# A change to a kernel

A Trainium2 kernel in raw Bass. Each change is traced through the code before it is run; then its result is given, and at the end why.

## The inputs

From the reference program:

~~~python
kernel_name = 'mk_early_fusion_embed_d1_tok_img768_r4_368948'
~~~

The reference program's inputs, by name, type and shape:

~~~text
x: float32 [4, 3, 224, 224]
x_txt: int32 [4, 512]
L0_tok_W: float32 [192, 768]
L0_tok_b: float32 [192]
L0_txt_basin_coords: float32 [32000, 64]
L0_txt_proj_w: float32 [192, 64]
L0_txt_norm_w: float32 [192]
L0_attn_time_decay: float32 [192]
L0_attn_time_first: float32 [192]
L0_attn_time_mix_k: float32 [1, 1, 192]
L0_attn_time_mix_v: float32 [1, 1, 192]
L0_attn_time_mix_r: float32 [1, 1, 192]
L0_attn_Wk: float32 [192, 192]
L0_attn_Wv: float32 [192, 192]
L0_attn_Wr: float32 [192, 192]
L0_attn_Wo: float32 [192, 192]
L0_ffn_Wg: float32 [192, 8]
L0_ffn_W1: float32 [8, 192, 384]
L0_ffn_b1: float32 [8, 384]
L0_ffn_W2: float32 [8, 384, 192]
L0_ffn_b2: float32 [8, 192]
~~~

## The kernel

This version passes the check below. Parts that the changes do not touch are left out, as marked.

~~~python
import concourse.bass as bass
from concourse import mybir
from contextlib import ExitStack
B, CH, HW, PATCH = 4, 3, 224, 16
D, PD, BASIN, VOCAB = 192, CH * PATCH * PATCH, 64, 32000
NP_, NT = (HW // PATCH) ** 2, 512
T = NP_ + NT
E, H = 8, 384
DA, DB = 128, D - 128
PAIR = 2
ROUNDS = B // PAIR
KP, KH, MOVE = PD // 128, H // 128, T // 2
TILES = [(0, NP_ // 2), (NP_ // 2, NP_ // 2)] + [(NP_ + 128 * j, 128) for j in range(NT // 128)]
NTILE = len(TILES)
NIMG = NP_ // 2
K = 2
EXP_TILES = -(-PAIR * T // 128)
SLOT_TILES = (K * PAIR * T + E * 127) // 128
SLOTS = SLOT_TILES * ROUNDS * 128
EPS, LN_EPS, RMS_EPS, MAXNORM = 1e-15, 1e-5, 1e-8, 1.0 - 0.004
ZMAX = 1.0 - 1e-7
def build(nc, xp, tokw, tokb, ids, basin, projt, normw, chan, attwa, attwb,
          w1a, w1b, w2, b2, wga, wgb, out, slot_x, slot_y):
    fp32, i32, u32 = mybir.dt.float32, mybir.dt.int32, mybir.dt.uint32
    ALU, ACT, AX = mybir.AluOpType, mybir.ActivationFunctionType, mybir.AxisListType
    ctx = ExitStack()
    with ctx:
        def sb(name, shape, dt=fp32):
            return ctx.enter_context(nc.sbuf_tensor(name, shape, dt))
        def sem(name):
            return ctx.enter_context(nc.semaphore(name))
        ident = sb("ident", [128, 128])
        ones = sb("ones", [128, 1])
        eiota = sb("eiota", [128, E])
        tokw_s = sb("tokw_s", [128, KP, D])
        tokb_s = sb("tokb_s", [128, D])
        normw_s = sb("normw_s", [128, D])
        projt_s = sb("projt_s", [BASIN, D])
        chan_s = sb("chan_s", [128, 5, 2])
        unmix = sb("unmix", [128, 5, 2])
        attwa_s = sb("attwa_s", [128, 4, D])
# ... lines 42 to 58 left out
        rin = sb("rin", [128, PAIR * 4])
        carry, carryp = sb("carry", [1, 1]), sb("carryp", [1, 2])
        h = sb("h", [128, B * NTILE, D])
        nrm2 = sb("nrm2", [128, PAIR * NTILE, D])
# ... lines 63 to 65 left out
        x3 = sb("x3", [128, 3, T + 1])
        xm = sb("xm", [128, 3, 3, T])
        zb = sb("zb", [128, 2, T])
        kvr = sb("kvr", [128, 3, 3, T])
        kvrf = kvr[:].rearrange("p m l t -> p (m l t)")
        NPX = KP * PAIR * NP_
        xsq, xp_s = (kvrf[:, n * NPX:(n + 1) * NPX].rearrange("p (k c) -> p k c", k=KP) for n in range(2))
        osc = sb("osc", [128, T + 1])
        psc = sb("psc", [128, T + 1])
        qsc = sb("qsc", [128, T + 1])
        dif = sb("dif", [128, 4, T])
        ex = sb("ex", [128, 4, T])
        exf = ex[:].rearrange("p s t -> p (s t)")
        emb = exf[:, 0:PAIR * 4 * D].rearrange("p (j d) -> p j d", d=D)
        rowt = exf[0:BASIN, PAIR * 4 * D:PAIR * 4 * (D + 128)].rearrange("p (j n) -> p j n", n=128)
        nrm = exf[:, 0:PAIR * NTILE * D].rearrange("p (n d) -> p n d", d=D)
        bv = sb("bv", [128, T])
        num = sb("num", [128, T])
        scr, scra = num[:, 0:D], num[:, D:2 * D]
        nu2 = sb("nu2", [128, T])
        den = sb("den", [128, T])
        ys = kvr[:, 0]
        na, nb, gatet = xm[:, 0, 0:PAIR, :], xm[0:DB, 1, 0:PAIR, :], xm[0:E, 2, 0:PAIR, :]
        sc = sb("sc", [128, PAIR * NTILE, E])
        m8 = sb("m8", [128, PAIR * NTILE, 8])
        i8 = sb("i8", [128, PAIR * NTILE, 8], u32)
        ixf = sb("ixf", [128, PAIR * NTILE, 2])
        pr = sb("pr", [128, 4, PAIR * NTILE])
        oh = sb("oh", [128, K, E, PAIR * NTILE])
        ohw = sb("ohw", [128, K, E, PAIR * NTILE])
        gate = sb("gate", [128, PAIR * NTILE, E])
        vmask = sb("vmask", [128, PAIR * NTILE])
        before = sb("before", [128, 128])
# ... lines 99 to 113 left out
        posg = sb("posg", [128, ROUNDS, K * PAIR * NTILE], u32)
        diff = dif[:].rearrange("p s t -> p (s t)")
        def pair_of(start, width):
            return [diff[:, start + n * width:start + (n + 1) * width] for n in range(2)]
        xin, hid, xta, xtb, hidt, yo = (pair_of(a, w) for a, w in
                                        ((0, D), (384, H), (1152, 128), (1408, 128), (1664, H), (2432, D)))
        NYG = K * PAIR * NTILE
        yg = [f[:, 0:NYG * D].rearrange("p (n d) -> p n d", d=D)
              for f in (xm[:].rearrange("p m l t -> p (m l t)"), kvrf)]
        NZ = SLOT_TILES * ROUNDS // 4
        zeros = xm[:].rearrange("p m l t -> p (m l t)")[:, 0:NZ * D]
        bank = [ctx.enter_context(nc.psum_tensor(f"bank{n}", [128, 512], fp32)) for n in range(8)]
        ids_in, emb_w_in, att_w_in, ffn_w_in = sem("ids_in"), sem("emb_w_in"), sem("att_w_in"), sem("ffn_w_in")
        xp_in, rows_in, out_done = sem("xp_in"), sem("rows_in"), sem("out_done")
        pool_c, vec_c, idc_ready = sem("pool_c"), sem("vec_c"), sem("idc_ready")
        vec = sem("vec")
        xsq_ready, img_mm, img_sb, img_S = sem("xsq_ready"), sem("img_mm"), sem("img_sb"), sem("img_S")
        a_act, a_vec = sem("a_act"), sem("a_vec")
        rowr_ready, rowt_mm, rowt_ready = sem("rowr_ready"), sem("rowt_mm"), sem("rowt_ready")
        emb_mm, emb_sb, ss_ready, rms_ready = sem("emb_mm"), sem("emb_sb"), sem("ss_ready"), sem("rms_ready")
        var_ready, std_ready, nrm_ready = sem("var_ready"), sem("std_ready"), sem("nrm_ready")
        tr_mm, tr_done = sem("tr_mm"), sem("tr_done")
        z_ready, z_used, xm_ready, kvr_mm, kvr_ready = (sem("z_ready"), sem("z_used"), sem("xm_ready"),
                                                        sem("kvr_mm"), sem("kvr_ready"))
        dif_ready, clip_ready, ex_ready, t2_ready, ys_ready = (sem("dif_ready"), sem("clip_ready"),
                                                               sem("ex_ready"), sem("t2_ready"), sem("ys_ready"))
        o_mm, o_added = sem("o_mm"), sem("o_added")
        gate_mm, gap_ready, e2_ready, gate_ready = sem("gate_mm"), sem("gap_ready"), sem("e2_ready"), sem("gate_ready")
        gt_mm, gt_ready, bias_mm, bias_added = sem("gt_mm"), sem("gt_ready"), sem("bias_mm"), sem("bias_added")
        zeros_set, zeros_in, mask_ready, rank_mm = sem("zeros_set"), sem("zeros_in"), sem("mask_ready"), sem("rank_mm")
        pos_ready, scattered, emap_ready = sem("pos_ready"), sem("scattered"), sem("emap_ready")
        x_in = [sem("x_in0"), sem("x_in1")]
        y_out = [sem("y_out0"), sem("y_out1")]
        xt_mm, xt_ready, up_mm, hid_ready = sem("xt_mm"), sem("xt_ready"), sem("up_mm"), sem("hid_ready")
        ht_mm, ht_ready, down_mm, yo_ready = sem("ht_mm"), sem("ht_ready"), sem("down_mm"), sem("yo_ready")
        y_added = sem("y_added")
        posg_ready, gathered, h_final = sem("posg_ready"), [sem("gathered0"), sem("gathered1")], sem("h_final")
        IMG_T = [(b * NTILE + t, b * NP_ + t * NIMG) for b in range(PAIR) for t in range(2)]
        TXT_T = [b * NTILE + 2 + j for b in range(PAIR) for j in range(4)]
        ALL_T = [(b, t, *TILES[t]) for b in range(PAIR) for t in range(NTILE)]
        TRG = [(b, t0, t1, TILES[t0][0], sum(TILES[t][1] for t in range(t0, t1)))
               for b in range(PAIR) for t0, t1 in ((0, 4), (4, 6))]
        LN = 2
        NG = 2 * len(TRG)
        NKVR = 3 * 3 * 2
        NSLOT = ROUNDS * SLOT_TILES
        NALL = PAIR * NTILE
        VEC = 107
        block = ctx.enter_context(nc.Block())
        def hr(i, g, p):
            return h[0:p, bass.ds(i * NALL + g, 1), :].rearrange("p o d -> p (o d)")
        def cleared(n):
            return slot_x[n * NZ * 128:(n + 1) * NZ * 128, :].rearrange("(p j) d -> p (j d)", p=128)
        @block.sync
        def _(sp):
            sp.dma_start(ids_s[:], ids).then_inc(ids_in, 16)
            for dst, src in ((tokw_s, tokw), (tokb_s, tokb.partition_broadcast(128)),
                             (normw_s, normw.partition_broadcast(128)), (projt_s, projt)):
                sp.dma_start(dst[:], src).then_inc(emb_w_in, 16)
            for dst, src in ((chan_s, chan), (attwa_s, attwa), (attwb_s, attwb)):
                sp.dma_start(dst[:], src).then_inc(att_w_in, 16)
            for dst, src in ((w1a_s, w1a), (w1b_s, w1b), (w2_s, w2), (b2_s, b2), (wga_s, wga), (wgb_s, wgb)):
                sp.dma_start(dst[:], src).then_inc(ffn_w_in, 16)
            sp.wait_ge(zeros_set, 1)
            for n in range(3):
                sp.dma_start(cleared(n), zeros).then_inc(zeros_in, 16)
            def load(s, par):
                sp.dma_start(xin[par], slot_x[bass.ds(s * 128, 128), :]).then_inc(x_in[par], 16)
            def store(s, par):
                sp.wait_ge(yo_ready, s + 1)
                sp.dma_start(slot_y[bass.ds(s * 128, 128), :], yo[par]).then_inc(y_out[par], 16)
            sp.wait_ge(scattered, 16 + 16 * NYG)
            sp.wait_ge(ys_ready, ROUNDS * 3)
            load(0, 0)
            load(1, 1)
# ... lines 189 to 191 left out
            def rows_and_answers(lo, hi):
                with sp.Fori(lo // 2, hi // 2) as q:
                    for par in range(2):
                        s = q * 2 + par
                        sp.wait_ge(xt_mm, s - 1)
                        load(s, par)
                        store(s - 4, par)
# ... lines 199 to 203 left out
            with sp.Fori(0, ROUNDS) as i:
                sp.wait_ge(h_final, i + 1)
                for b in range(PAIR):
                    for kind in (slice(0, 2), slice(2, NTILE)):
                        t0, p = TILES[kind][0]
                        n = len(TILES[kind])
                        dst = out[bass.ds(i * PAIR + b, 1), t0:t0 + n * p, :].rearrange("o (t p) d -> p (o t) d", p=p)
                        sp.dma_start(dst, h[0:p, bass.ds(i * NALL + b * NTILE + kind.start, n), :]).then_inc(out_done, 16)
            sp.wait_ge(out_done, 16 * 2 * PAIR * ROUNDS)
        @block.gpsimd
        def _(pool):
            nc.gpsimd.memset(ones[:], 1.0).then_inc(pool_c, 1)
            nc.gpsimd.memset(ident[:], 0.0).then_inc(pool_c, 1)
            nc.gpsimd.iota(eiota[:], [[1, E]], base=0, channel_multiplier=0,
                           allow_small_or_imprecise_dtypes=True).then_inc(pool_c, 1)
            pool.wait_ge(pool_c, 3)
            nc.gpsimd.affine_select(out=ident[:], in_=ident[:], compare_op=ALU.not_equal, fill=1.0, base=0,
                                    pattern=[[-1, 128]], channel_multiplier=1).then_inc(pool_c, 1)
            nc.gpsimd.memset(zeros, 0.0).then_inc(zeros_set, 1)
            pool.wait_ge(idc_ready, 1)
            for j in range(B * 4):
                nc.gpsimd.indirect_dma_start(
                    out=rows[:, j, :], out_offset=None, in_=basin,
                    in_offset=bass.IndirectOffsetOnAxis(ap=idc[:, j:j + 1], axis=0)).then_inc(rows_in, 16)
            pool.wait_ge(zeros_set, 1)
            pool.dma_start(cleared(3), zeros).then_inc(scattered, 16)
            nc.gpsimd.memset(all1[:], 1.0).then_inc(pool_c, 1)
            nc.gpsimd.memset(vmask[:], 1.0).then_inc(pool_c, 1)
            nc.gpsimd.iota(thr[:], [[128, EXP_TILES]], base=0, channel_multiplier=0,
                           allow_small_or_imprecise_dtypes=True).then_inc(pool_c, 1)
            nc.gpsimd.iota(siota[:], [[1, SLOT_TILES]], base=0, channel_multiplier=0,
                           allow_small_or_imprecise_dtypes=True).then_inc(pool_c, 1)
            pool.wait_ge(pool_c, 8)
            nc.gpsimd.affine_select(out=before[:], in_=all1[:], compare_op=ALU.is_gt, fill=0.0, base=0,
                                    pattern=[[1, 128]], channel_multiplier=-1).then_inc(pool_c, 1)
            for b in range(PAIR):
                cols = vmask[:, b * NTILE:b * NTILE + 2]
                nc.gpsimd.affine_select(out=cols, in_=cols, compare_op=ALU.is_gt, fill=0.0, base=NIMG,
                                        pattern=[[0, 2]], channel_multiplier=-1).then_inc(pool_c, 1)
            with pool.Fori(0, ROUNDS) as i:
                for l in range(3):
                    g = i * 3 + l
                    pool.wait_ge(dif_ready, g + 1)
                    nc.gpsimd.tensor_tensor(carryp[:, 0:1], ones[0:1, :], ones[0:1, :], op=ALU.mult)
                    for s in range(2):
                        nc.gpsimd.tensor_scalar(dif[:, 2 + s, :], dif[:, s, :], 3e38, 0.0, op0=ALU.min, op1=ALU.max)\
                            .then_inc(clip_ready, 1)
                    for s in range(2):
                        nc.gpsimd.tensor_scalar(dif[:, s, :], dif[:, s, :], 0.0, -3e38, op0=ALU.min, op1=ALU.max)\
                            .then_inc(clip_ready, 1)
                    pool.wait_ge(ex_ready, g * 4 + 4)
                    nc.gpsimd.tensor_tensor(nu2[:], ex[:, 3, :], kvr[:, 1, l, :], op=ALU.mult).then_inc(t2_ready, 1)
                pool.wait_ge(zeros_in, 16 * 3)
                pool.wait_ge(scattered, 16)
                pool.wait_ge(pos_ready, i + 1)
                nc.gpsimd.tensor_tensor(carryp[:, 1:2], ones[0:1, :], ones[0:1, :], op=ALU.mult)
                for n, (b, t, off, p) in enumerate(ALL_T):
                    for k in range(K):
                        c = k * NALL + n
                        nc.gpsimd.indirect_dma_start(
                            out=slot_x, out_offset=bass.IndirectOffsetOnAxis(ap=pos[0:p, c:c + 1], axis=0),
                            in_=nrm2[0:p, n, :], in_offset=None).then_inc(scattered, 16)
            for i in range(ROUNDS):
                pool.wait_ge(posg_ready, 1)
                for par in range(2):
                    pool.wait_ge(y_out[par], 16 * SLOT_TILES // 2 * (i + 1))
                for n, (b, t, off, p) in enumerate(ALL_T):
                    for k in range(K):
                        c = k * NALL + n
                        nc.gpsimd.indirect_dma_start(
                            out=yg[i][0:p, c, :], out_offset=None, in_=slot_y[0:(i + 1) * SLOT_TILES * 128, :],
                            in_offset=bass.IndirectOffsetOnAxis(ap=posg[0:p, i, c:c + 1], axis=0))\
                            .then_inc(gathered[i], 16)
        @block.scalar
        def _(act):
            with act.Fori(0, ROUNDS) as i:
# ... lines 280 to 294 left out
                act.wait_ge(a_vec, i * 4 + 3)
                nc.scalar.activation(st[:, 10, :], st[:, 9, :], ACT.Tanh, scale=0.5).then_inc(a_act, 1)
                for q in range(4):
                    act.wait_ge(a_vec, i * 4 + 4)
# ... lines 299 to 304 left out
                for g in range(2):
                    act.wait_ge(rowt_mm, i * 2 + g + 1)
                    nc.scalar.activation(rowt[:, 4 * g:4 * g + 4, :], bank[2 + g][0:BASIN, :].rearrange(
                        "p (j n) -> p j n", j=4), ACT.Copy).then_inc(rowt_ready, 1)
                for j in range(PAIR * 4):
                    act.wait_ge(emb_sb, i * 4 + j // 2 + 1)
# ... lines 311 to 314 left out
                act.wait_ge(ss_ready, (i + 1) * PAIR * 4)
                nc.scalar.activation(rin[:], ss[:], ACT.Sqrt, scale=1.0 / D, bias=eps_s[:, 1:2]).then_inc(rms_ready, 1)
                def layer_norm(n, dst):
                    act.wait_ge(var_ready, i * LN + n + 1)
                    nc.scalar.activation(rstd[:], mv[:, :, 1], ACT.Sqrt, bias=eps_s[:, 0:1]).then_inc(std_ready, 1)
                    for g in range(NG):
                        act.wait_ge(tr_mm, (i * LN + n) * NG + g + 1)
                        b, _, _, c0, cn = TRG[g // 2]
                        src = bank[g][0:DA if g % 2 == 0 else DB, 0:cn]
                        nc.scalar.activation(dst(b, g % 2, c0, cn), src, ACT.Copy).then_inc(tr_done, 1)
                layer_norm(0, lambda b, part, c0, cn:
                           x3[:, b, 1 + c0:1 + c0 + cn] if part == 0 else
                           x3[DB * b:DB * b + DB, 2, 1 + c0:1 + c0 + cn])
                act.wait_ge(tr_done, (i * LN + 1) * NG)
                act.wait_ge(att_w_in, 16 * 3)
                for m in range(3):
                    for l in range(3):
                        n = m * 3 + l
                        act.wait_ge(vec_c, 3)
                        if n >= 2:
                            act.wait_ge(xm_ready, i * 9 + n - 1)
                        nc.scalar.activation(zb[:, n % 2, :], x3[:, l, 0:T], ACT.Copy,
                                             scale=unmix[:, 2 + m, l // 2:l // 2 + 1]).then_inc(z_ready, 1)
                for n in range(NKVR):
                    m, l, half = n // 6, n // 2 % 3, n % 2
                    act.wait_ge(kvr_mm, i * NKVR + n + 1)
                    nc.scalar.activation(kvr[:, m, l, half * MOVE:half * MOVE + MOVE], bank[n % 8][:, 0:MOVE],
                                         ACT.Exp if m == 2 else ACT.Copy,
                                         scale=-1.0 if m == 2 else 1.0).then_inc(kvr_ready, 1)
                for l in range(3):
                    g = i * 3 + l
                    for s, (src, sign) in enumerate(((2, -1.0), (3, -1.0), (0, 1.0), (1, 1.0))):
                        act.wait_ge(clip_ready, g * 4 + s + 1)
                        nc.scalar.activation(ex[:, EXI[s], :], dif[:, src, :], ACT.Exp, scale=sign).then_inc(ex_ready, 1)
                layer_norm(1, lambda b, part, c0, cn: (na if part == 0 else nb)[:, b, c0:c0 + cn])
                act.wait_ge(gap_ready, i + 1)
                nc.scalar.activation(pr[:, 1, :], pr[:, 0, :], ACT.Exp).then_inc(e2_ready, 1)
                for g in range(len(TRG)):
                    act.wait_ge(gt_mm, i * len(TRG) + g + 1)
                    b, _, _, c0, cn = TRG[g]
                    nc.scalar.activation(gatet[:, b, c0:c0 + cn], bank[g][0:E, 0:cn], ACT.Copy).then_inc(gt_ready, 1)
            def gelu(s, par, first=False):
                act.wait_ge(up_mm, s + 1)
                if not first:
                    act.wait_ge(ht_mm, s - 1)
                nc.scalar.activation(hid[par], bank[2 + par][:, 0:H], ACT.Gelu).then_inc(hid_ready, 1)
            def answer(s, par, first=False):
                act.wait_ge(down_mm, s + 1)
                if not first:
                    act.wait_ge(y_out[par], y_stored(s, par))
                nc.scalar.activation(yo[par], bank[6 + par][:, 0:D], ACT.Copy).then_inc(yo_ready, 1)
            def y_stored(s, par):
                return s * 8 - 8 * par
# ... lines 368 to 381 left out
        def _(pe):
            pe.wait_ge(pool_c, 4)
            pe.wait_ge(emb_w_in, 16 * 4)
            with pe.Fori(0, ROUNDS) as i:
                pe.wait_ge(xp_in, 16 * i + 16)
                pe.wait_ge(xsq_ready, i + 1)
                for q in range(4):
# ... lines 389 to 396 left out
                    for k in range(KP):
                        last = nc.tensor.matmul(bank[q % 2][0:NIMG, D:D + 1], xsq[:, k, c0:c0 + NIMG], ones[:],
                                                start=(k == 0), stop=(k == KP - 1))
                    last.then_inc(img_mm, 1)
# ... lines 401 to 411 left out
                def transposes(n):
                    for g in range(NG):
                        b, t0, t1, c0, _ = TRG[g // 2]
                        f0, fn = (0, DA) if g % 2 == 0 else (DA, DB)
                        for t in range(t0, t1):
                            if g % 2 == 0:
                                pe.wait_ge(nrm_ready, (i * LN + n) * NALL + b * NTILE + t + 1)
                            off, p = TILES[t]
                            last = nc.tensor.transpose(bank[g][0:fn, off - c0:off - c0 + p],
                                                       (nrm, nrm2)[n][0:p, b * NTILE + t, f0:f0 + fn], ident[0:p, 0:p])
                        last.then_inc(tr_mm, 1)
                transposes(0)
                pe.wait_ge(att_w_in, 16 * 3)
                for n in range(NKVR):
                    m, l, half = n // 6, n // 2 % 3, n % 2
                    pe.wait_ge(xm_ready, i * 9 + 3 * m + 3)
                    if n >= 8:
                        pe.wait_ge(kvr_ready, i * NKVR + n - 7)
                    cols = slice(half * MOVE, half * MOVE + MOVE)
                    outs = [(l, 0, DA, 0)] if l < 2 else [(b, DA, D, DB * b) for b in range(PAIR)]
                    for b, o0, o1, at in outs:
                        dst = bank[n % 8][at:at + o1 - o0, 0:MOVE]
                        nc.tensor.matmul(dst, attwa_s[:, m, o0:o1], xm[:, m, b, cols], start=True, stop=False)
                        last = nc.tensor.matmul(dst, attwb_s[DB * b:DB * b + DB, m, o0:o1],
                                                xm[DB * b:DB * b + DB, m, 2, cols], start=False, stop=True)
                    last.then_inc(kvr_mm, 1)
                for n, (b, t, off, p) in enumerate(ALL_T):
                    pe.wait_ge(ys_ready, i * 3 + 3)
                    if n >= 8:
                        pe.wait_ge(o_added, i * NALL + n - 7)
                    dst = bank[n % 8][0:p, 0:D]
                    nc.tensor.matmul(dst, ys[:, b, off:off + p], attwa_s[:, 3, :], start=True, stop=False)
                    nc.tensor.matmul(dst, ys[DB * b:DB * b + DB, 2, off:off + p], attwb_s[DB * b:DB * b + DB, 3, :],
                                     start=False, stop=True).then_inc(o_mm, 1)
                transposes(1)
                pe.wait_ge(tr_done, (i + 1) * LN * NG)
                pe.wait_ge(ffn_w_in, 16 * 6)
                for n, (b, t, off, p) in enumerate(ALL_T):
                    dst = bank[7][0:p, E * n:E * n + E]
                    nc.tensor.matmul(dst, na[:, b, off:off + p], wga_s[:], start=True, stop=False)
                    last = nc.tensor.matmul(dst, nb[:, b, off:off + p], wgb_s[:], start=False, stop=True)
                last.then_inc(gate_mm, 1)
                pe.wait_ge(mask_ready, i + 1)
# ... lines 455 to 458 left out
                pe.wait_ge(gate_ready, i + 1)
                for g in range(len(TRG)):
                    b, t0, t1, c0, _ = TRG[g]
                    for t in range(t0, t1):
# ... lines 463 to 465 left out
                    last.then_inc(gt_mm, 1)
                pe.wait_ge(gt_ready, (i + 1) * len(TRG))
                for n, (b, t, off, p) in enumerate(ALL_T):
                    if n >= 3:
                        pe.wait_ge(bias_added, i * NALL + n - 2)
                    nc.tensor.matmul(bank[4 + n % 3][0:p, 0:D], gatet[:, b, off:off + p], b2_s[:],
                                     start=True, stop=True).then_inc(bias_mm, 1)
            def transpose_x(s, par, first=False):
                pe.wait_ge(x_in[par], s * 8 + 16 - 8 * par)
                if not first:
                    pe.wait_ge(xt_ready, s - 1)
                nc.tensor.transpose(bank[par][:, 0:128], xin[par][:, 0:DA], ident[:])
                nc.tensor.transpose(bank[par][0:DB, 128:256], xin[par][:, DA:D], ident[:]).then_inc(xt_mm, 1)
            def up(s, par, e, first=False):
                pe.wait_ge(xt_ready, s + 1)
                if not first:
                    pe.wait_ge(hid_ready, s - 1)
                dst = bank[2 + par][:, 0:H]
                nc.tensor.matmul(dst, xta[par], w1a_s[:, bass.ds(e, 1), :].rearrange("p o n -> p (o n)"),
                                 start=True, stop=False)
                nc.tensor.matmul(dst, xtb[par][0:DB + 1, :], w1b_s[:, bass.ds(e, 1), :].rearrange("p o n -> p (o n)"),
                                 start=False, stop=True).then_inc(up_mm, 1)
            def transpose_h(s, par, first=False):
                pe.wait_ge(hid_ready, s + 1)
                if not first:
                    pe.wait_ge(ht_ready, s - 1)
                for j in range(KH):
                    last = nc.tensor.transpose(bank[4 + par][:, 128 * j:128 * j + 128],
                                               hid[par][:, 128 * j:128 * j + 128], ident[:])
                last.then_inc(ht_mm, 1)
            def down(s, par, e, first=False):
                pe.wait_ge(ht_ready, s + 1)
                if not first:
                    pe.wait_ge(yo_ready, s - 1)
                for j in range(KH):
                    last = nc.tensor.matmul(bank[6 + par][:, 0:D], hidt[par][:, 128 * j:128 * j + 128],
                                            w2_s[:, bass.ds(e, 1), j, :].rearrange("p o n -> p (o n)"),
                                            start=(j == 0), stop=(j == KH - 1))
                last.then_inc(down_mm, 1)
            def expert(s):
                return pe.value_load(emap[0:1, bass.ds(s, 1)], min_val=0, max_val=E - 1)
            def slot_tile(s, par, first_down=False, first_x=False, first=False, next_x=True):
                up(s, par, expert(s), first=first)
                if next_x:
                    transpose_x(s + 1, 1 - par, first=first_x)
                down(s - 1, 1 - par, expert(s - 1), first=first_down)
                transpose_h(s, par, first=first)
# ... lines 513 to 525 left out
        def _(dve):
            V = nc.vector
            V.memset(x3[:, :, 0:1], 0.0)
            V.memset(slot0[:], 0.0)
            V.memset(osc[:, 0:1], -1e38).then_inc(o_mm, 1)
            V.memset(psc[:, 0:1], 0.0)
            V.memset(qsc[:, 0:1], 0.0)
# ... lines 533 to 540 left out
            dve.wait_ge(vec, 2)
            V.tensor_scalar(idc[:], idf[:, 1, :], 0.0, float(VOCAB - 1), op0=ALU.max, op1=ALU.min).then_inc(idc_ready, 1)
            dve.wait_ge(emb_w_in, 16 * 4)
            V.tensor_tensor_reduce(out=scr, in0=tokb_s[:], in1=tokb_s[:], scale=1.0, scalar=0.0,
# ... lines 545 to 547 left out
            dve.wait_ge(att_w_in, 16 * 3)
            V.tensor_scalar(unmix[:], chan_s[:], -1.0, 1.0, op0=ALU.mult, op1=ALU.add).then_inc(vec_c, 1)
            dve.wait_ge(vec_c, 3)
            dve.wait_ge(pool_c, 11)
            PRE = 3
            with dve.Fori(0, ROUNDS) as i:
                steps = [0]
                def link(ins, alone=False):
                    steps[0] += 1
                    ins.then_inc(vec, 1)
                    dve.wait_ge(vec, i * VEC + PRE + steps[0])
                    if alone:
                        V.memset(carry[:], 0.0)
# ... lines 561 to 571 left out
                def row(n):
                    return st[:, n, :]
# ... lines 574 to 627 left out
                link(V.reciprocal(row(22), row(21)))
                link(V.tensor_scalar(row(22), row(22), MAXNORM, 1.0, op0=ALU.mult, op1=ALU.min))
                for q in range(4):
                    g = IMG_T[q][0]
                    V.tensor_scalar(hr(i, g, NIMG), hr(i, g, NIMG), st[:, 22, q:q + 1], None, op0=ALU.mult)
                dve.wait_ge(rms_ready, i + 1)
                link(V.reciprocal(rin[:], rin[:]))
                for j, g in enumerate(TXT_T):
                    last = V.scalar_tensor_tensor(hr(i, g, 128), emb[:, j, :], rin[:, j:j + 1], normw_s[:],
                                                  op0=ALU.mult, op1=ALU.mult)
                link(last, alone=True)
                def layer_norm(n):
                    for g, (b, t, off, p) in enumerate(ALL_T):
                        last = V.bn_stats(bn[0:p, g, :], hr(i, g, p))
                    link(last, alone=True)
                    for g, (b, t, off, p) in enumerate(ALL_T):
                        last = V.bn_aggr(mv[0:p, g, :], bn[0:p, g, :])
                    last.then_inc(var_ready, 1)
                    dve.wait_ge(std_ready, i * LN + n + 1)
                    link(V.reciprocal(rstd[:], rstd[:]))
                    for g, (b, t, off, p) in enumerate(ALL_T):
                        V.tensor_scalar((nrm, nrm2)[n][0:p, g, :], hr(i, g, p), mv[0:p, g, 0:1], rstd[0:p, g:g + 1],
                                        op0=ALU.subtract, op1=ALU.mult).then_inc(nrm_ready, 1)
                layer_norm(0)
                dve.wait_ge(scattered, 16)
                dve.wait_ge(zeros_in, 16 * 3)
                dve.wait_ge(tr_done, (i * LN + 1) * NG)
                for m in range(3):
                    for l in range(3):
                        n = m * 3 + l
                        dve.wait_ge(z_ready, i * 9 + n + 1)
                        V.scalar_tensor_tensor(xm[:, m, l, :], x3[:, l, 1:T + 1], chan_s[:, 2 + m, l // 2:l // 2 + 1],
                                               zb[:, n % 2, :], op0=ALU.mult, op1=ALU.add).then_inc(xm_ready, 1)
                for l in range(3):
                    g = i * 3 + l
                    k, v, er = (kvr[:, m, l, :] for m in range(3))
                    w, u = chan_s[:, 0, l // 2:l // 2 + 1], chan_s[:, 1, l // 2:l // 2 + 1]
                    dve.wait_ge(kvr_ready, i * NKVR + 2 * l + 2)
                    link(V.tensor_tensor_scan(osc[:, 1:T + 1], w.to_broadcast([128, T]), k, -1e38,
                                              op0=ALU.add, op1=ALU.max))
                    V.scalar_tensor_tensor(dif[:, 0, :], osc[:, 0:T], w, k, op0=ALU.add, op1=ALU.subtract)
                    V.scalar_tensor_tensor(dif[:, 1, :], k, u, osc[:, 0:T], op0=ALU.add, op1=ALU.subtract)\
                        .then_inc(dif_ready, 1)
                    dve.wait_ge(kvr_ready, i * NKVR + 6 + 2 * l + 2)
                    dve.wait_ge(ex_ready, g * 4 + 1)
                    link(V.tensor_tensor(bv[:], ex[:, 0, :], v, op=ALU.mult))
                    dve.wait_ge(ex_ready, g * 4 + 3)
                    V.tensor_tensor_scan(psc[:, 1:T + 1], ex[:, 2, :], bv[:], 0.0, op0=ALU.mult, op1=ALU.add)
                    link(V.tensor_tensor_scan(qsc[:, 1:T + 1], ex[:, 2, :], ex[:, 0, :], 0.0, op0=ALU.mult, op1=ALU.add))
                    V.tensor_tensor(num[:], ex[:, 1, :], psc[:, 0:T], op=ALU.mult)
                    link(V.tensor_tensor(den[:], ex[:, 1, :], qsc[:, 0:T], op=ALU.mult))
                    dve.wait_ge(ex_ready, g * 4 + 4)
                    link(V.tensor_tensor(den[:], den[:], ex[:, 3, :], op=ALU.add))
                    dve.wait_ge(kvr_ready, i * NKVR + 12 + 2 * l + 2)
                    link(V.scalar_tensor_tensor(den[:], er, 1.0, den[:], op0=ALU.add, op1=ALU.mult))
                    dve.wait_ge(t2_ready, g + 1)
                    link(V.tensor_tensor(num[:], num[:], nu2[:], op=ALU.add))
                    link(V.reciprocal(den[:], den[:]))
                    V.tensor_tensor(ys[:, l, :], num[:], den[:], op=ALU.mult).then_inc(ys_ready, 1)
                for n, (b, t, off, p) in enumerate(ALL_T):
                    dve.wait_ge(o_mm, i * NALL + n + 2)
                    V.tensor_tensor(hr(i, n, p), bank[n % 8][0:p, 0:D], hr(i, n, p), op=ALU.add).then_inc(o_added, 1)
                dve.wait_ge(o_added, (i + 1) * NALL)
                dve.wait_ge(scattered, i * 16 * NYG + 16)
                V.memset(carry[:], 0.0)
                layer_norm(1)
                dve.wait_ge(gate_mm, i + 1)
                for b in range(PAIR):
                    for p, t0, t1 in ((NIMG, 0, 2), (128, 2, NTILE)):
                        n0, n1 = b * NTILE + t0, b * NTILE + t1
                        last = V.tensor_copy(sc[0:p, n0:n1, :], bank[7][0:p, E * n0:E * n1].rearrange(
                            "p (n e) -> p n e", e=E))
                link(last, alone=True)
                for n in range(NALL):
                    last = V.max(m8[:, n, :], sc[:, n, :])
                link(last, alone=True)
                for n in range(NALL):
                    last = V.max_index(i8[:, n, :], m8[:, n, :], sc[:, n, :])
                V.tensor_tensor(pr[:, 0, :], m8[:, :, 1], m8[:, :, 0], op=ALU.subtract).then_inc(gap_ready, 1)
                link(last)
                link(V.tensor_copy(ixf[:], i8[:, :, 0:2]))
# ... lines 709 to 726 left out
                def flat(ap):
                    return ap.rearrange("p e n -> p (e n)")
                total, sums, slot, prod = (cnt[:, n] for n in range(4))
                link(V.tensor_copy(flat(total), bank[7][:, E * NALL:2 * E * NALL]))
                link(V.tensor_tensor_scan(flat(sums), ones[:].to_broadcast([128, E * NALL]), flat(total), 0.0,
                                          op0=ALU.mult, op1=ALU.add))
                link(V.tensor_tensor(sums, sums, total, op=ALU.subtract))
                link(V.tensor_reduce(per_e[:, 0, :], total, axis=AX.X, op=ALU.add))
                over_s = [128, E, EXP_TILES]
                link(V.tensor_tensor(over[:], per_e[:, 0, :].rearrange("p (e o) -> p e o", o=1).to_broadcast(over_s),
                                     thr[:].rearrange("p (o j) -> p o j", o=1).to_broadcast(over_s), op=ALU.is_gt))
                link(V.tensor_reduce(per_e[:, 1, :], over[:], axis=AX.X, op=ALU.add))
                link(V.tensor_tensor_scan(per_e[:, 2, :], ones[:].to_broadcast([128, E]), per_e[:, 1, :], 0.0,
                                          op0=ALU.mult, op1=ALU.add))
                link(V.tensor_tensor(per_e[:, 3, :], per_e[:, 2, :], per_e[:, 1, :], op=ALU.subtract))
                link(V.scalar_tensor_tensor(per_e[:, 4, :], per_e[:, 3, :], 128.0, sums[:, :, 0],
                                            op0=ALU.mult, op1=ALU.subtract))
# ... lines 744 to 758 left out
                link(V.tensor_scalar_add(slot0[:], slot0[:], float(SLOT_TILES * 128)))
                for n, (b, t, off, p) in enumerate(ALL_T):
                    dve.wait_ge(bias_mm, i * NALL + n + 1)
                    V.tensor_tensor(hr(i, n, p), bank[4 + n % 3][0:p, 0:D], hr(i, n, p), op=ALU.add)\
# ... lines 763 to 768 left out
            def x_out(s, par, first=False):
                dve.wait_ge(xt_mm, s + 1)
                if not first:
                    dve.wait_ge(up_mm, s - 1)
                V.tensor_copy(xta[par], bank[par][:, 0:128])
                V.tensor_copy(xtb[par][0:DB, :], bank[par][0:DB, 128:256]).then_inc(xt_ready, 1)
            def h_out(s, par, first=False):
                dve.wait_ge(ht_mm, s + 1)
                if not first:
                    dve.wait_ge(down_mm, s - 1)
                V.tensor_copy(hidt[par], bank[4 + par][:, 0:H]).then_inc(ht_ready, 1)
# ... lines 780 to 791 left out
            h_out(NSLOT - 1, 1)
            for i in range(ROUNDS):
                dve.wait_ge(gathered[i], 16 * NYG)
                for k in range(K):
                    if k:
                        dve.wait_ge(y_added, i * K * NALL + NALL)
                    for n, (b, t, off, p) in enumerate(ALL_T):
                        g = i * NALL + n
                        V.scalar_tensor_tensor(h[0:p, g, :], yg[i][0:p, k * NALL + n, :], prob_all[0:p, i, k, n:n + 1],
                                               h[0:p, g, :], op0=ALU.mult, op1=ALU.add).then_inc(y_added, 1)
                dve.wait_ge(y_added, (i + 1) * K * NALL)
                V.memset(carry[:], 0.0).then_inc(h_final, 1)
EXI = (0, 1, 2, 3)
_INS = [("xp", (128, KP, B * NP_)), ("tokw", (128, KP, D)), ("tokb", (D,)), ("ids", (128, B * 4)),
        ("basin", (VOCAB, BASIN)), ("projt", (BASIN, D)), ("normw", (D,)), ("chan", (128, 5, 2)),
        ("attwa", (128, 4, D)), ("attwb", (128, 4, D)), ("w1a", (DA, E, H)), ("w1b", (DB + 1, E, H)),
        ("w2", (128, E, KH, D)), ("b2", (E, D)), ("wga", (DA, E)), ("wgb", (DB, E))]
def kernel(x, x_txt, L0_tok_W, L0_tok_b, L0_txt_basin_coords, L0_txt_proj_w, L0_txt_norm_w,
           L0_attn_time_decay, L0_attn_time_first, L0_attn_time_mix_k, L0_attn_time_mix_v, L0_attn_time_mix_r,
           L0_attn_Wk, L0_attn_Wv, L0_attn_Wr, L0_attn_Wo,
           L0_ffn_Wg, L0_ffn_W1, L0_ffn_b1, L0_ffn_W2, L0_ffn_b2):
    import numpy as np
    import concourse.bacc as bacc
    from concourse.bass_utils import run_bass_kernel_spmd
    side = HW // PATCH
# ... lines 817 to 838 left out
    for name, shape in _INS:
# ... lines 840 to 842 left out
        args.append(nc.dram_tensor(name, a.shape, mybir.dt.from_np(a.dtype), kind="ExternalInput").ap())
    args.append(nc.dram_tensor("out", (B, T, D), mybir.dt.float32, kind="ExternalOutput").ap())
    for name in ("slot_x", "slot_y"):
        args.append(nc.dram_tensor(name, (SLOTS, D), mybir.dt.float32, kind="Internal").ap())
# ... lines 847 to 850 left out
~~~

## The check

Each version is built for the chip and then run in the instruction-level simulator with its race detector on. The run must end, and the outputs must be finite and agree with the reference within bounds. A version can fail by a data race, a semaphore race, a deadlock, NaN or inf, wrong values, a read of memory that it has not written, or a refusal by the build. The simulator fills memory that was never written with NaN and refuses most reads of bytes that still belong to an earlier tile. The race detector takes semaphore waits and drains, with what follows from them, as order. Queue order serves between TensorE's matmuls and transposes, except in the row-tile case below; on another engine it does not order a compute instruction's write after an earlier compute instruction's read, whatever the distance. It also counts as data races, when nothing orders them, two engines on one PSUM bank and 32-partition quadrant, reads included; two matmuls from different row tiles of one tiling mode into one bank and quadrant; and two Pool instructions in which different Q7 cores both read or both write the same 16 partitions, the cores being counted from each operand's start partition. A wait on an engine's compute instruction covers its earlier compute instructions. Most reads of SBUF or PSUM bytes last written under another tensor's name are refused, padding included.

## Change 1, to the kernel above

~~~diff
--- before.py
+++ after.py
@@ -79,10 +79,13 @@
         emb = exf[:, 0:PAIR * 4 * D].rearrange("p (j d) -> p j d", d=D)
         rowt = exf[0:BASIN, PAIR * 4 * D:PAIR * 4 * (D + 128)].rearrange("p (j n) -> p j n", n=128)
         nrm = exf[:, 0:PAIR * NTILE * D].rearrange("p (n d) -> p n d", d=D)
+        exl = [[ex[:, s, :] for s in range(4)],
+               [xm[:, 0, 0, :], xm[:, 0, 1, :], xm[:, 0, 2, :], zb[:, 0, :]]]
         bv = sb("bv", [128, T])
         num = sb("num", [128, T])
         scr, scra = num[:, 0:D], num[:, D:2 * D]
-        nu2 = sb("nu2", [128, T])
+        nu2_s = sb("nu2_s", [128, T])
+        nu2 = [nu2_s[:], zb[:, 1, :]]
         den = sb("den", [128, T])
         ys = kvr[:, 0]
         na, nb, gatet = xm[:, 0, 0:PAIR, :], xm[0:DB, 1, 0:PAIR, :], xm[0:E, 2, 0:PAIR, :]
@@ -135,7 +138,7 @@
         tr_mm, tr_done = sem("tr_mm"), sem("tr_done")
         z_ready, z_used, xm_ready, kvr_mm, kvr_ready = (sem("z_ready"), sem("z_used"), sem("xm_ready"),
                                                         sem("kvr_mm"), sem("kvr_ready"))
-        dif_ready, clip_ready, ex_ready, t2_ready, ys_ready = (sem("dif_ready"), sem("clip_ready"),
+        dif_ready, relu_ready, ex_ready, t2_ready, ys_ready = (sem("dif_ready"), sem("relu_ready"),
                                                                sem("ex_ready"), sem("t2_ready"), sem("ys_ready"))
         o_mm, o_added = sem("o_mm"), sem("o_added")
         gate_mm, gap_ready, e2_ready, gate_ready = sem("gate_mm"), sem("gap_ready"), sem("e2_ready"), sem("gate_ready")
@@ -155,7 +158,8 @@
                for b in range(PAIR) for t0, t1 in ((0, 4), (4, 6))]
         LN = 2
         NG = 2 * len(TRG)
-        NKVR = 3 * 3 * 2
+        KVR = [(0, 0), (0, 1), (1, 0), (2, 0), (0, 2), (1, 1), (2, 1), (1, 2), (2, 2)]
+        NKVR = len(KVR) * 2
         NSLOT = ROUNDS * SLOT_TILES
         NALL = PAIR * NTILE
         VEC = 107
@@ -243,16 +247,8 @@
             with pool.Fori(0, ROUNDS) as i:
                 for l in range(3):
                     g = i * 3 + l
-                    pool.wait_ge(dif_ready, g + 1)
-                    nc.gpsimd.tensor_tensor(carryp[:, 0:1], ones[0:1, :], ones[0:1, :], op=ALU.mult)
-                    for s in range(2):
-                        nc.gpsimd.tensor_scalar(dif[:, 2 + s, :], dif[:, s, :], 3e38, 0.0, op0=ALU.min, op1=ALU.max)\
-                            .then_inc(clip_ready, 1)
-                    for s in range(2):
-                        nc.gpsimd.tensor_scalar(dif[:, s, :], dif[:, s, :], 0.0, -3e38, op0=ALU.min, op1=ALU.max)\
-                            .then_inc(clip_ready, 1)
                     pool.wait_ge(ex_ready, g * 4 + 4)
-                    nc.gpsimd.tensor_tensor(nu2[:], ex[:, 3, :], kvr[:, 1, l, :], op=ALU.mult).then_inc(t2_ready, 1)
+                    nc.gpsimd.tensor_tensor(nu2[l % 2], exl[l % 2][3], kvr[:, 1, l, :], op=ALU.mult).then_inc(t2_ready, 1)
                 pool.wait_ge(zeros_in, 16 * 3)
                 pool.wait_ge(scattered, 16)
                 pool.wait_ge(pos_ready, i + 1)
@@ -335,17 +331,35 @@
                             act.wait_ge(xm_ready, i * 9 + n - 1)
                         nc.scalar.activation(zb[:, n % 2, :], x3[:, l, 0:T], ACT.Copy,
                                              scale=unmix[:, 2 + m, l // 2:l // 2 + 1]).then_inc(z_ready, 1)
-                for n in range(NKVR):
-                    m, l, half = n // 6, n // 2 % 3, n % 2
-                    act.wait_ge(kvr_mm, i * NKVR + n + 1)
-                    nc.scalar.activation(kvr[:, m, l, half * MOVE:half * MOVE + MOVE], bank[n % 8][:, 0:MOVE],
-                                         ACT.Exp if m == 2 else ACT.Copy,
-                                         scale=-1.0 if m == 2 else 1.0).then_inc(kvr_ready, 1)
-                for l in range(3):
+                def evacuate(first, last):
+                    for n in range(2 * first, 2 * last):
+                        m, l = KVR[n // 2]
+                        half = n % 2 * MOVE
+                        act.wait_ge(kvr_mm, i * NKVR + n + 1)
+                        nc.scalar.activation(kvr[:, m, l, half:half + MOVE], bank[n % 8][:, 0:MOVE],
+                                             ACT.Exp if m == 2 else ACT.Copy,
+                                             scale=-1.0 if m == 2 else 1.0).then_inc(kvr_ready, 1)
+                def exponentials(l):
                     g = i * 3 + l
-                    for s, (src, sign) in enumerate(((2, -1.0), (3, -1.0), (0, 1.0), (1, 1.0))):
-                        act.wait_ge(clip_ready, g * 4 + s + 1)
-                        nc.scalar.activation(ex[:, EXI[s], :], dif[:, src, :], ACT.Exp, scale=sign).then_inc(ex_ready, 1)
+                    for s, sign in ((0, 1.0), (2, -1.0), (1, -1.0), (3, 1.0)):
+                        dst = exl[l % 2][s]
+                        if (l, s) == (0, 0):
+                            act.wait_ge(dif_ready, g + 1)
+                        elif s == 0:
+                            act.wait_ge(dif_ready, g + 1)
+                            if l == 2:
+                                act.wait_ge(ys_ready, g - 1)
+                        n = g * 4 + (0, 2, 1, 3).index(s)
+                        nc.scalar.activation(dst, dif[:, 2 * (l % 2) + s % 2, :], ACT.Relu, scale=sign)\
+                            .then_inc(relu_ready, 1)
+                        act.wait_ge(relu_ready, n + 1)
+                        nc.scalar.activation(dst, dst, ACT.Exp, scale=-1.0).then_inc(ex_ready, 1)
+                evacuate(0, 2)
+                exponentials(0)
+                evacuate(2, 5)
+                exponentials(1)
+                evacuate(5, 9)
+                exponentials(2)
                 layer_norm(1, lambda b, part, c0, cn: (na if part == 0 else nb)[:, b, c0:c0 + cn])
                 act.wait_ge(gap_ready, i + 1)
                 nc.scalar.activation(pr[:, 1, :], pr[:, 0, :], ACT.Exp).then_inc(e2_ready, 1)
@@ -423,7 +437,7 @@
                 transposes(0)
                 pe.wait_ge(att_w_in, 16 * 3)
                 for n in range(NKVR):
-                    m, l, half = n // 6, n // 2 % 3, n % 2
+                    (m, l), half = KVR[n // 2], n % 2
                     pe.wait_ge(xm_ready, i * 9 + 3 * m + 3)
                     if n >= 8:
                         pe.wait_ge(kvr_ready, i * NKVR + n - 7)
@@ -658,32 +672,45 @@
                         dve.wait_ge(z_ready, i * 9 + n + 1)
                         V.scalar_tensor_tensor(xm[:, m, l, :], x3[:, l, 1:T + 1], chan_s[:, 2 + m, l // 2:l // 2 + 1],
                                                zb[:, n % 2, :], op0=ALU.mult, op1=ALU.add).then_inc(xm_ready, 1)
-                for l in range(3):
-                    g = i * 3 + l
-                    k, v, er = (kvr[:, m, l, :] for m in range(3))
-                    w, u = chan_s[:, 0, l // 2:l // 2 + 1], chan_s[:, 1, l // 2:l // 2 + 1]
-                    dve.wait_ge(kvr_ready, i * NKVR + 2 * l + 2)
+                def got(m, l):
+                    dve.wait_ge(kvr_ready, i * NKVR + 2 * KVR.index((m, l)) + 2)
+                def differences(l):
+                    k, w, u = kvr[:, 0, l, :], chan_s[:, 0, l // 2:l // 2 + 1], chan_s[:, 1, l // 2:l // 2 + 1]
+                    got(0, l)
+                    if l:
+                        dve.wait_ge(dif_ready, i * 3 + l)
                     link(V.tensor_tensor_scan(osc[:, 1:T + 1], w.to_broadcast([128, T]), k, -1e38,
                                               op0=ALU.add, op1=ALU.max))
-                    V.scalar_tensor_tensor(dif[:, 0, :], osc[:, 0:T], w, k, op0=ALU.add, op1=ALU.subtract)
-                    V.scalar_tensor_tensor(dif[:, 1, :], k, u, osc[:, 0:T], op0=ALU.add, op1=ALU.subtract)\
+                    V.scalar_tensor_tensor(dif[:, 2 * (l % 2), :], osc[:, 0:T], w, k, op0=ALU.add, op1=ALU.subtract)
+                    V.scalar_tensor_tensor(dif[:, 2 * (l % 2) + 1, :], k, u, osc[:, 0:T], op0=ALU.add, op1=ALU.subtract)\
                         .then_inc(dif_ready, 1)
-                    dve.wait_ge(kvr_ready, i * NKVR + 6 + 2 * l + 2)
+                def sums(l):
+                    g, (wkv, old, decay, now) = i * 3 + l, exl[l % 2]
+                    got(1, l)
+                    if l:
+                        dve.wait_ge(ys_ready, g)
                     dve.wait_ge(ex_ready, g * 4 + 1)
-                    link(V.tensor_tensor(bv[:], ex[:, 0, :], v, op=ALU.mult))
+                    link(V.tensor_tensor(bv[:], wkv, kvr[:, 1, l, :], op=ALU.mult))
+                    dve.wait_ge(ex_ready, g * 4 + 2)
+                    V.tensor_tensor_scan(psc[:, 1:T + 1], decay, bv[:], 0.0, op0=ALU.mult, op1=ALU.add)
+                    link(V.tensor_tensor_scan(qsc[:, 1:T + 1], decay, wkv, 0.0, op0=ALU.mult, op1=ALU.add))
                     dve.wait_ge(ex_ready, g * 4 + 3)
-                    V.tensor_tensor_scan(psc[:, 1:T + 1], ex[:, 2, :], bv[:], 0.0, op0=ALU.mult, op1=ALU.add)
-                    link(V.tensor_tensor_scan(qsc[:, 1:T + 1], ex[:, 2, :], ex[:, 0, :], 0.0, op0=ALU.mult, op1=ALU.add))
-                    V.tensor_tensor(num[:], ex[:, 1, :], psc[:, 0:T], op=ALU.mult)
-                    link(V.tensor_tensor(den[:], ex[:, 1, :], qsc[:, 0:T], op=ALU.mult))
+                    V.tensor_tensor(num[:], old, psc[:, 0:T], op=ALU.mult)
+                    link(V.tensor_tensor(den[:], old, qsc[:, 0:T], op=ALU.mult))
                     dve.wait_ge(ex_ready, g * 4 + 4)
-                    link(V.tensor_tensor(den[:], den[:], ex[:, 3, :], op=ALU.add))
-                    dve.wait_ge(kvr_ready, i * NKVR + 12 + 2 * l + 2)
-                    link(V.scalar_tensor_tensor(den[:], er, 1.0, den[:], op0=ALU.add, op1=ALU.mult))
+                    link(V.tensor_tensor(den[:], den[:], now, op=ALU.add))
+                    got(2, l)
+                    link(V.scalar_tensor_tensor(den[:], kvr[:, 2, l, :], 1.0, den[:], op0=ALU.add, op1=ALU.mult))
                     dve.wait_ge(t2_ready, g + 1)
-                    link(V.tensor_tensor(num[:], num[:], nu2[:], op=ALU.add))
+                    link(V.tensor_tensor(num[:], num[:], nu2[l % 2], op=ALU.add))
                     link(V.reciprocal(den[:], den[:]))
                     V.tensor_tensor(ys[:, l, :], num[:], den[:], op=ALU.mult).then_inc(ys_ready, 1)
+                differences(0)
+                differences(1)
+                sums(0)
+                differences(2)
+                sums(1)
+                sums(2)
                 for n, (b, t, off, p) in enumerate(ALL_T):
                     dve.wait_ge(o_mm, i * NALL + n + 2)
                     V.tensor_tensor(hr(i, n, p), bank[n % 8][0:p, 0:D], hr(i, n, p), op=ALU.add).then_inc(o_added, 1)
@@ -801,7 +828,6 @@
                                                h[0:p, g, :], op0=ALU.mult, op1=ALU.add).then_inc(y_added, 1)
                 dve.wait_ge(y_added, (i + 1) * K * NALL)
                 V.memset(carry[:], 0.0).then_inc(h_final, 1)
-EXI = (0, 1, 2, 3)
 _INS = [("xp", (128, KP, B * NP_)), ("tokw", (128, KP, D)), ("tokb", (D,)), ("ids", (128, B * 4)),
         ("basin", (VOCAB, BASIN)), ("projt", (BASIN, D)), ("normw", (D,)), ("chan", (128, 5, 2)),
         ("attwa", (128, 4, D)), ("attwb", (128, 4, D)), ("w1a", (DA, E, H)), ("w1b", (DB + 1, E, H)),
~~~

### Trace

**Step 1. The hunks in order.**
- Aliases: adds `exl`, where set 0 is `ex` slots 0..3 and set 1 is `xm[:, 0, 0..2]` plus `zb[:, 0]`. `nu2` becomes a list of `nu2_s` and `zb[:, 1]`.
- Semaphores: `clip_ready` is replaced by `relu_ready`.
- `KVR`: a new order of the nine (m, l) products. `NKVR` stays 9*2 = 18.
- Pool: the four clips, the carry op and the `dif_ready` wait are removed. The product now reads `exl[l % 2][3]` and `kvr[:, 1, l, :]`.
- ACT: `evacuate(first, last)` and `exponentials(l)` are interleaved as 0..2, exp 0, 2..5, exp 1, 5..9, exp 2. The clip becomes a Relu.
- PE: (m, l) is taken from `KVR`.
- DVE: the loop is split into `differences` and `sums`; `dif` uses slots 2*(l%2) and 2*(l%2)+1.
- `EXI` is removed.

**Step 2. Names, space, counts.** `nu2_s` has the size that `nu2` had, so space does not grow. The views in `exl` and `nu2` keep the tensor names `ex`, `xm`, `zb`. `EXI` was used only in the removed line. Links: `differences` has 1. `sums` has bv, qsc, den, den+now, the er product, num and reciprocal, which is 7. The total is 8 per l. The old body had osc, bv, qsc, den, den, den, num, reciprocal = 8. `VEC = 107` still agrees.

**Step 3. May ACT overwrite `xm[:, 0]` in `exponentials(1)`?** PE reads `xm[:, 0]` for (0,0), (0,1), (0,2), at indices 0, 1, 4, i.e. n = 0..3 and 8, 9. Before `exponentials(1)`, ACT runs `evacuate(2, 5)`, whose last wait is `kvr_mm >= i*18 + 10`. All m = 0 reads are then finished. For `zb[:, 0]`, the last DVE reader is product 8. PE's n = 6 is (2, 0), which waits `xm_ready >= i*9 + 9`, and ACT has seen `kvr_mm >= i*18 + 8`. `zb[:, 1]` follows from the same chain, since Pool waits on a later `ex_ready`. No conflict here.

**Step 4. Is `exl[0]` free for l = 2?** Its readers for l = 0 are DVE in `sums(0)` and Pool. ACT waits `ys_ready >= g - 1`, which is 1 in round 0. DVE reached that after `t2_ready >= 1`, so Pool's read is covered too. The s = 0 wait precedes all four Relus.

**Step 5. `dif` and `osc` reuse.** `differences(2)` rewrites `dif` slots 0, 1. It comes after `sums(0)`, which waited `ex_ready >= 4`, so ACT's Relu reads are over. `osc` is rewritten in `differences(1)` after `dif_ready >= i*3 + 1`, and in `differences(2)` after i*3 + 2. These waits cover the earlier reads on DVE. For `psc`, `qsc`, `num` and `bv`, `ys_ready >= g` does the same for l = 1, 2.

**Step 6. PE banks.** n = 8 waits `kvr_ready >= i*18 + 1`, n = 17 waits i*18 + 10. ACT evacuates in n order. Could ACT and PE block each other? `exponentials(0)` needs `dif_ready >= 1`, which needs `kvr_ready >= 2`, given by `evacuate(0, 2)`. `exponentials(1)` needs `differences(1)`, which needs only (0, 1). `exponentials(2)` needs `differences(2)`, behind `sums(0)`. That needs (1, 0) and (2, 0), evacuated in 2..5, and `t2_ready >= 1`, for which Pool needs `ex_ready >= 4`. Nothing here is circular.

**Step 7. Does Pool's product have its `kvr` operand?** Pool's lines are:
`pool.wait_ge(ex_ready, g * 4 + 4)` and `nc.gpsimd.tensor_tensor(nu2[l % 2], exl[l % 2][3], kvr[:, 1, l, :], op=ALU.mult)`.
Before the change, ACT evacuated all 18 halves ahead of the first exponential, so `ex_ready` implied every `kvr` write. Now, in round 0:
- l = 0: `ex_ready` reaches 4 at the end of `exponentials(0)`. ACT has evacuated only `KVR[0]`, `KVR[1]` = (0,0), (0,1). `kvr[:, 1, 0, :]` is `KVR[2]`, n = 4, 5, issued afterwards in `evacuate(2, 5)`.
- l = 1: Pool waits 8, reached at the end of `exponentials(1)`. (1, 1) is `KVR[5]`, n = 10, 11, in `evacuate(5, 9)`, again later.
- l = 2: Pool waits 12. (1, 2) is `KVR[7]`, evacuated before `exponentials(2)`. Sound.

Does another wait order Pool after `kvr_ready`? The printed Pool loop has none; the next waits, on `zeros_in`, `scattered` and `pos_ready`, stand after all three products. DVE does wait with `got(1, l)`, but that holds DVE only. Nor does ACT wait on `t2_ready` before n = 4. So ACT's writes of `kvr[:, 1, 0, :]` and Pool's read have no order in either direction. The engines run their own streams and meet only through semaphores, as the Trainium skill's architecture overview states. This is a data race in SBUF.

**Step 8. Could that read be of unwritten memory instead?** `kvr[:, 1, 0]` is columns 2124..2831 of `kvrf`. `xsq` and `xp_s` each take 6*2*196 = 2352 columns and together cover 0..4703 under the same tensor. Their writers are partly left out, but PE uses `xsq` and `xp_in` gates a load, so the bytes appear to hold stale finite data.

**Step 9. Do the exponentials keep their meaning?** Old: `ex[1]` = exp(-max(dif1, 0)) and `ex[3]` = exp(min(dif1, 0)), with dif1 = k + u - osc. New s = 1 has sign -1.0, giving exp(-relu(-dif1)) = exp(min(dif1, 0)). s = 3 has sign 1.0, giving exp(-relu(dif1)). These two are swapped, while s = 0 and s = 2 agree with the old ones. At column 0, `osc` is -1e38, so dif1 is about 1e38. Then `old` = 1 and `now` = 0, and `qsc[:, 0]` is 0. So `den` = 1*0 + 0 = 0, its reciprocal is inf, and `num` is 0, whose product with inf is NaN. This is a second fault, reached at the end of `sums(0)`.

**Step 10. Which comes first?** `sums(0)` reaches its reciprocal only after `t2_ready >= 1`, after Pool's racing read, and after `got(2, 0)`, i.e. `kvr_ready >= 8`, after ACT's n = 4, 5 writes. Both sides of the race have therefore executed before any NaN can exist. The race holds on every schedule, since no semaphore links the pair. The expected outcome is a data race between ACT's evacuation of `kvr[:, 1, 0, :]` and Pool's product for l = 0, with the NaN of step 9 behind it.

Verdict before the run: it fails with a data race (chance of passing: 2 in 100).

### Result

The version failed with a data race.

~~~text
RaceCondition: Single-core race (core 0)
READ(kvr) without proper synchronization with prior op WRITE(kvr) which is Activation instruction #56, but this READ is only synchronized with Activation instructions through #55.
Prior Instruction I-880 : ACT Activation wait:S[kvr_mm]>=R[Activation_tmp_877] out=[dt.float32@kvr_set+2124:[[6372, 128], [1, 354]]] in=[dt.float32@bank4_set:[[512, 128], [1, 354]], 0, 1, 0] func=ActivationFunctionType.Copy  update:S[kvr_ready]++1
Current Instruction I-337 :  PL TensorTensor wait:S[ex_ready]>=R[Pool_tmp_334] out=[dt.float32@nu2_s_set:[[708, 128], [1, 708]]] in=[dt.float32@ex_set+2124:[[2832, 128], [1, 708]], dt.float32@kvr_set+2124:[[6372, 128], [1, 708]]] op=AluOpType.mult  update:S[t2_ready]++1
~~~

## Trying a fix

Step 7 found it: I-337 is Pool's l = 0 product, reading `kvr` from column 2124; I-880 is ACT's n = 4 write there. Its `ex_ready` wait reaches only Activation #55, not #56. Pool needs a `kvr_ready` wait, also for l = 1; step 9's swapped signs need exchanging.

~~~diff
--- before.py
+++ after.py
@@ -248,4 +248,5 @@
                 for l in range(3):
                     g = i * 3 + l
+                    pool.wait_ge(kvr_ready, i * NKVR + 2 * KVR.index((1, l)) + 2)
                     pool.wait_ge(ex_ready, g * 4 + 4)
                     nc.gpsimd.tensor_tensor(nu2[l % 2], exl[l % 2][3], kvr[:, 1, l, :], op=ALU.mult).then_inc(t2_ready, 1)
@@ -342,5 +343,5 @@
                 def exponentials(l):
                     g = i * 3 + l
-                    for s, sign in ((0, 1.0), (2, -1.0), (1, -1.0), (3, 1.0)):
+                    for s, sign in ((0, 1.0), (2, -1.0), (1, 1.0), (3, -1.0)):
                         dst = exl[l % 2][s]
                         if (l, s) == (0, 0):
~~~

Pool now waits for `kvr_ready` 6, 12 and 16 in round 0, past both halves of each operand. ACT reaches these counts without needing the product being held, so no cycle forms. The exchanged signs restore `old` = 0 and `now` = 1 at column 0. No link, increment or byte of space is added. The remaining risk is an order in left-out lines that leaned on the removed Pool clips. Chance of passing: 88 in 100.

The patched version passed the check.

The run confirms that the two hunks together pass; neither was run alone, and the patched version was not run on a chip. The patch cures both faults. It gives up only the overlap of Pool's l = 0 and l = 1 products with evacuations they must follow; the l = 2 wait adds no order, since `ex_ready` already covered that operand. All three products share the mended line. The forecast's doubt about left-out lines did not show.

## Why change 1 failed

The deciding rule comes from the check: a wait on an engine's compute instruction covers its earlier compute instructions, and none issued later. Before the change ACT evacuated all 18 halves ahead of any exponential, so Pool's wait on `ex_ready` covered its `kvr` operand as well. The Trainium skill's architecture overview adds that engines run in parallel and meet only through semaphores, so a chip could multiply stale `kvr` bytes too (not run).

The trace in hindsight. The verdict was right. Step 7 decided it, naming the pair that the race detector then reported.

One phrase is too narrow. Step 6 says `differences(1)` "needs only (0, 1)". It also waits `dif_ready >= i*3 + 1`, as step 5 itself records; no cycle follows from that. Step 8 rested partly on left-out writers of `xsq` and `xp_s`, and the message, being a race, does not test it.

The second fault, the swapped signs of step 9, recounts correctly from the code: column 0 gives 0 times inf. No run reached it, since the patched version exchanges the signs together with the added wait. The race of step 7 at l = 1 was never reported either; the same added wait covers it.

To carry over. When a producer's instructions are interleaved so that some writes move behind an increment, check each consumer on other engines that relied on that increment to cover them, and find which wait now covers each operand.
